# A change to a kernel

A Trainium2 kernel in raw Bass. Each change is traced through the code before it is run; then its result is given, and at the end why.

## The inputs

From the reference program:

~~~python
kernel_name = 'mk_cond_seq_d1_seqx_r4_5a38b0'
_drawn_inputs = setup_inputs
def setup_inputs(seed: int=0):
    np.random.seed(seed)
    _w = jnp.asarray
    def _rec_inputs():
        import jax
        import jax.numpy as jnp
        _rk = jax.random.key(seed)
        x = -0.0003929 + 0.9999 * jax.random.normal(jax.random.fold_in(_rk, 1), (16, 256, 256), jnp.float32)
        _lenS = 256 - jax.random.randint(jax.random.fold_in(_rk, 7), (16,), 0, max(1, 256 // 4) + 1, jnp.int32)
        _lenS2 = 256 - jax.random.randint(jax.random.fold_in(_rk, 8), (16,), 0, max(1, 256 // 4) + 1, jnp.int32)
        cond_256 = -0.0209273 + 1.04763 * jax.random.normal(jax.random.fold_in(_rk, 11), (16, 64), jnp.float32)
        return (x, cond_256)
    x, cond_256 = _rec_inputs()
    def _L0_cond_setup():
        import jax, jax.numpy as jnp
        import numpy as np
        EPS = 1e-06
        def act_quant(x):
            scale = 127.0 / jnp.clip(jnp.max(jnp.abs(x), axis=-1, keepdims=True), 1e-05, None)
            return jnp.clip(jnp.round(x * scale), -128.0, 127.0) / scale
        def weight_quant(w):
            scale = 1.0 / jnp.clip(jnp.mean(jnp.abs(w)), 1e-05, None)
            return jnp.clip(jnp.round(w * scale), -1.0, 1.0) / scale
        key = jax.random.key(seed)
        k0, k1, k2, k3, k4 = jax.random.split(key, 5)
        B, S, D, FF, C = (4, 1024, 256, 1024, 64)
        return {'x': jax.random.normal(k0, (B, S, D), jnp.float32), 'cond': jax.random.normal(k1, (B, C), jnp.float32), 'norm_w': jax.random.normal(k2, (D, C), jnp.float32) * 0.02, 'up_w': jax.random.normal(k3, (2 * FF, D), jnp.float32) * 0.02, 'down_w': jax.random.normal(k4, (D, FF), jnp.float32) * 0.02}
    _L0_cond_all = _L0_cond_setup()
    _L0_cond_in = {k: v for k, v in _L0_cond_all.items() if k in ('norm_w', 'up_w', 'down_w')}
    del _L0_cond_all
    return {'x': x, 'cond_256': cond_256, 'L0_cond_norm_w': _L0_cond_in['norm_w'], 'L0_cond_up_w': _L0_cond_in['up_w'], 'L0_cond_down_w': _L0_cond_in['down_w']}
def setup_inputs(seed=0):
    import zlib
    import numpy as np
    out = dict(_drawn_inputs(seed))
    spreads = {}
    factors = {'cond_256': 8.0, 'L0_cond_norm_w': 8.0}
    for name, (base, spread) in spreads.items():
        noise = np.random.default_rng([zlib.crc32(name.encode()), seed]).standard_normal(out[name].shape)
        drawn = base * np.exp(spread * noise) if base else spread * noise
        out[name] = jnp.asarray(drawn.astype(out[name].dtype))
    for name, factor in factors.items():
        out[name] = (out[name] * factor).astype(out[name].dtype)
    return out
~~~

## The kernel

This version passes the check below.

~~~python
from contextlib import ExitStack
import concourse.bass as bass
from concourse import mybir
P = 128
F32 = mybir.dt.float32
F32R = mybir.dt.float32r
BF16 = mybir.dt.bfloat16
FP16 = mybir.dt.float16
I32 = mybir.dt.int32
ALU = mybir.AluOpType
ACT = mybir.ActivationFunctionType
AX = mybir.AxisListType
EPS = 1e-6
CLIP = 1e-5
QMAX = 127.0
ROUND = 1.5 * 2.0 ** 23
FP16_BIAS = 1536.0
ROUND_FP16 = ROUND + 0x6600
WARM_UP = 9
RSQRT_SEED = float(0x5F3759DF)
RSQRT_STEPS = 3
def gated_ffn(nc, x_rows, x_cols, cond_norm_t, up_t, down_t, out_rows):
    bodies, _, K, body_tokens = x_cols.shape
    batches, _, per_batch, D = x_rows.shape
    C = cond_norm_t.shape[0]
    UP_BLOCKS, BLOCK = up_t.shape[1], up_t.shape[3]
    HALVES = UP_BLOCKS // 2
    FF = HALVES * BLOCK
    FCH = FF // P
    TILES = body_tokens // P
    ROWS = TILES // per_batch
    TOK = per_batch * P
    assert K * P == D and FCH * P == FF and bodies * ROWS == batches
    with ExitStack() as ctx:
        def sb(name, shape, dt):
            return ctx.enter_context(nc.sbuf_tensor(name, shape, dt))
        def psum(name, shape, dt):
            return ctx.enter_context(nc.psum_tensor(name, shape, dt))
        def sem(name):
            return ctx.enter_context(nc.semaphore(name))
        x_sb = sb("x_sb", [P, batches, per_batch, D], F32)
        xt_sb = sb("xt_sb", [P, bodies, K, body_tokens], F32)
        up_sb = sb("up_sb", [P, UP_BLOCKS, K, BLOCK], F32)
        down_sb = sb("down_sb", [P, FCH, D], F32)
        cond_norm_sb = sb("cond_norm_sb", [C, batches + D], F32)
        cond_sb = cond_norm_sb[:, 0:batches]
        norm_sb = cond_norm_sb[:, batches:batches + D].rearrange("c (k p) -> c k p", k=K)
        up_hi = sb("up_hi", [P, UP_BLOCKS, K, BLOCK], F32R)
        up_lo = sb("up_lo", [P, UP_BLOCKS, K, BLOCK], F32R)
        xs_hi = sb("xs_hi", [P, ROWS, K, TOK], F32R)
        xs_lo = sb("xs_lo", [P, ROWS, K, TOK], F32R)
        down_round = sb("down_round", [P, FCH, D], F32)
        down_abs = sb("down_abs", [P, FCH, D], F32)
        down_q = sb("down_q", [P, FCH, D], BF16)
        h_q = sb("h_q", [P, 2, FCH, P], BF16)
        gelu = sb("gelu", [P, HALVES, BLOCK], F32)
        h = sb("h", [P, 2, FF + 2], F32)
        h_round = sb("h_round", [P, 2, FF], F32)
        h_int = sb("h_int", [P, 2, FF], BF16)
        scale_sb = sb("scale_sb", [P, K, batches], F32)
        ones = sb("ones", [P, P], F32)
        round_bias = sb("round_bias", [P, 1], F32)
        last_round_bias = sb("last_round_bias", [P, 1], F32)
        ident = sb("ident", [P, P], FP16)
        warm = sb("warm", [P, BLOCK], BF16)
        square = sb("square", [P, TILES, D], F32)
        sumsq = sb("sumsq", [P, TILES], F32)
        ms = sb("ms", [P, TILES], F32)
        rs = sb("rs", [P, TILES], F32)
        rs_quant = sb("rs_quant", [P, TILES], F32)
        rs_next = sb("rs_next", [P, TILES], F32)
        newton = sb("newton", [P, TILES], F32)
        absmax = sb("absmax", [P, 1], F32)
        rowmax = sb("rowmax", [P, 2], F32)
        inverse = sb("inverse", [P, 1], F32)
        quant = sb("quant", [P, 2], F32)
        dequant = sb("dequant", [P, 2], F32)
        down_sum = sb("down_sum", [P, 1], F32)
        down_mean = sb("down_mean", [P, 1], F32)
        down_scale = sb("down_scale", [P, 1], F32)
        down_factor = sb("down_factor", [P, 1], F32)
        LAST_PARTS = [slice(0, BLOCK // 2), slice(BLOCK // 2, BLOCK)]
        gate_ps = [psum(f"gate_ps{c}", [P, BLOCK], F32) for c in range(HALVES)]
        val_ps = [psum(f"val_ps{c}", [P, BLOCK], F32) for c in range(HALVES)]
        last_turn_ps = [ps[:, :].bitcast(FP16) for ps in gate_ps]
        setup_ps = psum("setup_ps", [P, 512], F32)
        last_val_ps = [val_ps[HALVES - 1], setup_ps]
        y_ps = [psum(f"y_ps{n}", [P, 512], F32) for n in range(2)]
        spare_ps = psum("spare_ps", [P, BLOCK], F32)
        first_ps = [[gate_ps[0], val_ps[0], gate_ps[1], val_ps[1]], [setup_ps, spare_ps, y_ps[0], y_ps[1]]]
        cond_loaded = sem("cond_loaded")
        up_loaded = [[sem(f"up_loaded{n}{k}") for k in range(K)] for n in range(UP_BLOCKS)]
        down_loaded = sem("down_loaded")
        xt_first_loaded = [sem(f"xt_first_loaded{k}") for k in range(K)]
        x_first_loaded = sem("x_first_loaded")
        xt_loaded = sem("xt_loaded")
        x_loaded = sem("x_loaded")
        stored = sem("stored")
        sp_passed = sem("sp_passed")
        pool_passed = sem("pool_passed")
        ones_ready = sem("ones_ready")
        bias_ready = sem("bias_ready")
        warm_ready = sem("warm_ready")
        ident_zero = sem("ident_zero")
        ident_ready = sem("ident_ready")
        scale_ps_ready = sem("scale_ps_ready")
        scale_ready = sem("scale_ready")
        up_hi_ready = sem("up_hi_ready")
        up_lo_ready = sem("up_lo_ready")
        down_sum_ready = sem("down_sum_ready")
        down_sum_ps_ready = sem("down_sum_ps_ready")
        down_step = sem("down_step")
        down_scale_ready = sem("down_scale_ready")
        down_round_ready = sem("down_round_ready")
        down_clip_ready = sem("down_clip_ready")
        down_q_ready = sem("down_q_ready")
        sumsq_ready = sem("sumsq_ready")
        ms_ready = sem("ms_ready")
        newton_step = sem("newton_step")
        rs_ready = sem("rs_ready")
        xs_hi_ready = sem("xs_hi_ready")
        xs_first_ready = sem("xs_first_ready")
        xs_ready = sem("xs_ready")
        gate_ready = sem("gate_ready")
        val_ready = sem("val_ready")
        gelu_ready = sem("gelu_ready")
        h_ready = sem("h_ready")
        absmax_ready = sem("absmax_ready")
        rowmax_ready = sem("rowmax_ready")
        inverse_ready = sem("inverse_ready")
        quant_ready = sem("quant_ready")
        dequant_ready = sem("dequant_ready")
        round_ready = sem("round_ready")
        h_int_ready = sem("h_int_ready")
        turned = [sem(f"turned{n}") for n in range(2)]
        y_ready = sem("y_ready")
        y_done = sem("y_done")
        last_val_ready = sem("last_val_ready")
        last_h_ready = sem("last_h_ready")
        last_rounded = [sem(f"last_rounded{c}") for c in range(HALVES)]
        last_turned = [sem(f"last_turned{c}") for c in range(HALVES)]
        last_h_q_ready = [sem(f"last_h_q_ready{c}") for c in range(HALVES)]
        block = ctx.enter_context(nc.Block())
        def wait_alone(engine, semaphore, value, passed):
            engine.wait_ge(semaphore, value)
            engine.sem_inc(passed, 1)
        def of_slot(i, j):
            return i * (TILES // 2) + j // 2
        def products(i, j, c, first):
            return c * 2 + j + 1 if first and j < 2 else (i * TILES + j) * HALVES + c + 1
        def before(i, j):
            return (i, j - 1) if j >= 1 else (i - 1, j - 1 + TILES)
        def two_before(i, j):
            return before(*before(i, j))
        @block.sync
        def _(sp):
            def load_body(i):
                sp.wait_ge(xt_loaded, 16 * i)
                sp.wait_ge(x_loaded, 16 * i)
                sp.dma_start(x_sb[:, bass.ds(i * ROWS, ROWS), :, :],
                             x_rows[bass.ds(i * ROWS, ROWS)].rearrange("b p j d -> p b j d"))\
                    .then_inc(x_loaded, 16)
                sp.dma_start(xt_sb[:, bass.ds(i, 1), :, :].rearrange("p o k t -> p (o k t)"),
                             x_cols[bass.ds(i, 1)].rearrange("o p k t -> p (o k t)"))\
                    .then_inc(xt_loaded, 16)
            def store_row(b):
                sp.wait_ge(y_done, (b + 1) * per_batch)
                sp.dma_start(out_rows[bass.ds(b, 1)].rearrange("o p j d -> (o p) (j d)"),
                             x_sb[:, bass.ds(b, 1), :, :].rearrange("p o j d -> p (o j d)")).then_inc(stored, 16)
            def turn(t, slot, reused):
                if reused:
                    wait_alone(sp, y_ready, t - 1, sp_passed)
                wait_alone(sp, h_int_ready, t + 1, sp_passed)
                sp.dma_start_transpose(h_q[:, slot, :, :], h_int[:, slot, :]).then_inc(turned[slot], 16)
            def body(i, first, load, last):
                for j in range(TILES):
                    if not (last and j == TILES - 1):
                        turn(i * TILES + j, j % 2, not (first and j < 2))
                    if j % per_batch == 1 and not (first and j == 1):
                        store_row(i * ROWS + j // per_batch - 1)
                    if load and j == 1:
                        load_body(i + 2)
            sp.dma_start(cond_norm_sb[:, :], cond_norm_t).then_inc(cond_loaded, 16)
            for n in range(UP_BLOCKS):
                for k in range(K):
                    if n == 0:
                        sp.dma_start(xt_sb[:, 0, k, 0:TOK], x_cols[0, :, k, 0:TOK]).then_inc(xt_first_loaded[k], 16)
                    sp.dma_start(up_sb[:, n, k, :], up_t[:, n, k, :]).then_inc(up_loaded[n][k], 16)
                if n == 0:
                    sp.dma_start(x_sb[:, 0, :, :], x_rows[0]).then_inc(x_first_loaded, 16)
            sp.dma_start(xt_sb[:, 0, :, TOK:body_tokens], x_cols[0, :, :, TOK:body_tokens]).then_inc(xt_loaded, 16)
            sp.dma_start(x_sb[:, 1, :, :], x_rows[1]).then_inc(x_loaded, 16)
            sp.dma_start(down_sb[:, :, :], down_t).then_inc(down_loaded, 16)
            load_body(1)
            body(0, True, True, False)
            with sp.Fori(1, bodies - 2) as i:
                body(i, False, True, False)
            body(bodies - 2, False, False, False)
            body(bodies - 1, False, False, True)
            for j in range(per_batch):
                sp.wait_ge(y_done, (batches - 1) * per_batch + j + 1)
                sp.dma_start(out_rows[batches - 1, :, j, :], x_sb[:, batches - 1, j, :]).then_inc(stored, 16)
            sp.wait_ge(stored, 16 * (batches - 1 + per_batch))
        @block.gpsimd
        def _(pool):
            def rsqrt(chain, tiles):
                v, y, w = ms[:, tiles], rs_next[:, tiles], newton[:, tiles]
                steps = 1 + 4 * RSQRT_STEPS
                nc.gpsimd.tensor_scalar(v, sumsq[:, tiles], 1.0 / D, EPS, ALU.mult, ALU.add).then_inc(ms_ready, 1)
                pool_wait(ms_ready, chain + 1)
                nc.gpsimd.tensor_scalar(y.bitcast(I32), v.bitcast(I32), -0.5, RSQRT_SEED, ALU.mult, ALU.add)\
                    .then_inc(newton_step, 1)
                for n in range(RSQRT_STEPS):
                    at = chain * steps + 4 * n
                    pool_wait(newton_step, at + 1)
                    nc.gpsimd.tensor_tensor(w, y, y, ALU.mult).then_inc(newton_step, 1)
                    pool_wait(newton_step, at + 2)
                    nc.gpsimd.tensor_tensor(w, w, v, ALU.mult).then_inc(newton_step, 1)
                    pool_wait(newton_step, at + 3)
                    nc.gpsimd.tensor_scalar(w, w, -0.5, 1.5, ALU.mult, ALU.add).then_inc(newton_step, 1)
                    pool_wait(newton_step, at + 4)
                    nc.gpsimd.tensor_tensor(y, w, y, ALU.mult).then_inc(newton_step, 1)
                pool_wait(newton_step, (chain + 1) * steps)
            def use_rs(tiles):
                nc.gpsimd.tensor_scalar(rs_quant[:, tiles], rs_next[:, tiles], QMAX, None, ALU.mult)\
                    .then_inc(rs_ready, 1)
                nc.gpsimd.tensor_copy(rs[:, tiles], rs_next[:, tiles]).then_inc(rs_ready, 1)
            def pool_wait(semaphore, value):
                wait_alone(pool, semaphore, value, pool_passed)
            nc.gpsimd.memset(round_bias[:, :], ROUND).then_inc(bias_ready, 1)
            nc.gpsimd.memset(last_round_bias[:, :], ROUND_FP16).then_inc(bias_ready, 1)
            nc.gpsimd.memset(warm[:, :], 0.0).then_inc(warm_ready, 1)
            nc.gpsimd.memset(ones[:, :], 1.0).then_inc(ones_ready, 1)
            nc.gpsimd.memset(ident[:, :], 0.0).then_inc(ident_zero, 1)
            pool.wait_ge(ident_zero, 1)
            nc.gpsimd.affine_select(out=ident[:, :], in_=ident[:, :], compare_op=ALU.not_equal, fill=1.0,
                                    base=0, pattern=[[-1, P]], channel_multiplier=1).then_inc(ident_ready, 1)
            early, late = slice(0, TILES // 2), slice(TILES // 2, TILES)
            pool.wait_ge(sumsq_ready, TILES // 2)
            rsqrt(0, early)
            use_rs(early)
            pool.wait_ge(sumsq_ready, TILES)
            rsqrt(1, late)
            use_rs(late)
            pool.wait_ge(down_loaded, 16)
            pool.wait_ge(down_scale_ready, 1)
            nc.gpsimd.tensor_scalar(down_round[:, :, :], down_sb[:, :, :], down_scale[:, :], ROUND,
                                    ALU.mult, ALU.add).then_inc(down_round_ready, 1)
            with pool.Fori(1, bodies) as i:
                pool_wait(sumsq_ready, (i + 1) * TILES)
                rsqrt(i + 1, slice(0, TILES))
                pool_wait(quant_ready, i * TILES - TILES // 2)
                use_rs(early)
                pool_wait(quant_ready, i * TILES)
                use_rs(late)
        @block.tensor
        def _(pe):
            def parts(b_slot, j):
                tokens = slice((j % per_batch) * P, (j % per_batch + 1) * P)
                for k in range(K):
                    yield k, xs_hi[:, b_slot, k, tokens], up_hi
                    yield k, xs_hi[:, b_slot, k, tokens], up_lo
                    yield k, xs_lo[:, b_slot, k, tokens], up_hi
            def first_products():
                for n in range(UP_BLOCKS):
                    for k in range(K):
                        if n == 0:
                            pe.wait_ge(xs_first_ready, k + 1)
                        pe.wait_ge(up_hi_ready, n * K + k + 1)
                        for j in range(2):
                            out, tokens = first_ps[j][n], slice(j * P, (j + 1) * P)
                            nc.tensor.matmul(out[:, :], xs_hi[:, 0, k, tokens], up_hi[:, n, k, :],
                                             start=(k == 0), stop=False)
                            nc.tensor.matmul(out[:, :], xs_lo[:, 0, k, tokens], up_hi[:, n, k, :],
                                             start=False, stop=False)
                        pe.wait_ge(up_lo_ready, n * K + k + 1)
                        for j in range(2):
                            out, tokens = first_ps[j][n], slice(j * P, (j + 1) * P)
                            mm = nc.tensor.matmul(out[:, :], xs_hi[:, 0, k, tokens], up_lo[:, n, k, :],
                                                  start=False, stop=(k == K - 1))
                            if k == K - 1:
                                mm.then_inc(val_ready if n % 2 else gate_ready, 1)
            def up_product(out, j, n, columns, done):
                every = list(parts(j // per_batch, j))
                for m, (k, x_part, up_part) in enumerate(every):
                    mm = nc.tensor.matmul(out[:, 0:columns.stop - columns.start], x_part, up_part[:, n, k, columns],
                                          start=(m == 0), stop=(m == len(every) - 1))
                mm.then_inc(done, 1)
            def gate_half(i, j, c, first):
                pe.wait_ge(gelu_ready, HALVES * (0 if first and j == 2 else i * TILES + j - 1) + c + 1)
                up_product(gate_ps[c], j, 2 * c, slice(0, BLOCK), gate_ready)
            def val_half(i, j, c, first):
                pe.wait_ge(h_ready, HALVES * (0 if first and j == 2 else i * TILES + j - 1) + c + 1)
                up_product(val_ps[c], j, 2 * c + 1, slice(0, BLOCK), val_ready)
            def last_val_half():
                c = HALVES - 1
                pe.wait_ge(h_ready, HALVES * (bodies * TILES - 1))
                for out, part in zip(last_val_ps, LAST_PARTS):
                    up_product(out, TILES - 1, 2 * c + 1, part, last_val_ready)
            def down_product(i, j, reused):
                t, slot = i * TILES + j, j % 2
                pe.wait_ge(turned[slot], 16 * (of_slot(i, j) + 1))
                if reused:
                    pe.wait_ge(y_done, t - 1)
                for n in range(FCH):
                    mm = nc.tensor.matmul(y_ps[slot][:, 0:D], h_q[:, slot, n, :], down_q[:, n, :],
                                          start=(n == 0), stop=(n == FCH - 1))
                mm.then_inc(y_ready, 1)
            def body(i, first, last):
                for j in range(2 if first else 0, TILES):
                    if j % per_batch == 0:
                        pe.wait_ge(xs_ready, i * ROWS + j // per_batch)
                    gate_half(i, j, 0, first)
                    if first and j == 2:
                        pe.wait_ge(ones_ready, 1)
                        pe.wait_ge(down_sum_ready, 1)
                        pe.wait_ge(gelu_ready, HALVES + 1)
                        nc.tensor.matmul(setup_ps[:, 0:1], ones[:, :], down_sum[:, :], start=True, stop=True)\
                            .then_inc(down_sum_ps_ready, 1)
                    val_half(i, j, 0, first)
                    gate_half(i, j, 1, first)
                    if not first:
                        down_product(*two_before(i, j), True)
                    if last and j == TILES - 1:
                        last_val_half()
                    else:
                        val_half(i, j, 1, first)
                    if first:
                        if j == 2:
                            pe.wait_ge(down_q_ready, 1)
                            pe.wait_ge(gelu_ready, 2 * HALVES)
                        else:
                            pe.wait_ge(h_ready, 2 * HALVES)
                        down_product(0, j - 2, False)
            pe.wait_ge(cond_loaded, 16)
            for k in range(K):
                mm = nc.tensor.matmul(setup_ps[:, k * batches:(k + 1) * batches], norm_sb[:, k, :], cond_sb,
                                      start=True, stop=True)
            mm.then_inc(scale_ps_ready, 1)
            pe.wait_ge(warm_ready, 1)
            for n in range(WARM_UP):
                nc.tensor.matmul(y_ps[0][:, :], warm[:, 0:P], warm[:, :], start=True, stop=True)
            pe.wait_ge(scale_ready, 1)
            first_products()
            body(0, True, False)
            with pe.Fori(1, bodies - 1) as i:
                body(i, False, False)
            body(bodies - 1, False, True)
            down_product(bodies - 1, TILES - 2, True)
            pe.wait_ge(ident_ready, 1)
            slot = (TILES - 1) % 2
            low = h_round[:, slot, :].bitcast(FP16).rearrange("p (f two) -> p f two", two=2)[:, :, 0]
            half = FCH // HALVES
            for c in (1, 0):
                pe.wait_ge(last_rounded[c], 1)
                for n in range(half):
                    f = c * half + n
                    mm = nc.tensor.transpose(last_turn_ps[c][:, n * P:(n + 1) * P], low[:, f * P:(f + 1) * P],
                                             ident[:, :])
                mm.then_inc(last_turned[c], 1)
            pe.wait_ge(y_done, bodies * TILES - 2)
            for c in (1, 0):
                pe.wait_ge(last_h_q_ready[c], 1)
                for n in range(half):
                    f = c * half + n
                    mm = nc.tensor.matmul(y_ps[slot][:, 0:D], h_q[:, slot, f, :], down_q[:, f, :],
                                          start=(f == half), stop=(f == half - 1))
            mm.then_inc(y_ready, 1)
        @block.scalar
        def _(act):
            def sum_of_squares(i, j):
                row = x_sb[:, bass.ds(i * ROWS + j // per_batch, 1), j % per_batch, :]\
                    .rearrange("p o d -> p (o d)")
                nc.scalar.activation(square[:, j, :], row, ACT.Square,
                                     accum_out=sumsq[:, j:j + 1]).then_inc(sumsq_ready, 1)
            def gelu_half(i, j, c, first):
                t = i * TILES + j
                act.wait_ge(gate_ready, products(i, j, c, first))
                if c == 0 and j in (0, TILES // 2):
                    act.wait_ge(rs_ready, 4 * i + (2 if j == 0 else 4))
                if not (first and j == 0):
                    act.wait_ge(h_ready, HALVES * (t - 1) + c + 1)
                gate = first_ps[j][2 * c] if first and j < 2 else gate_ps[c]
                nc.scalar.activation(gelu[:, c, :], gate[:, :], ACT.Gelu,
                                     scale=rs[:, j:j + 1]).then_inc(gelu_ready, 1)
            def round_rows(t, slot, reused):
                act.wait_ge(quant_ready, t + 1)
                if reused:
                    act.wait_ge(h_int_ready, t - 1)
                nc.scalar.activation(h_round[:, slot, :], h[:, slot, 0:FF], ACT.Identity,
                                     scale=quant[:, slot:slot + 1], bias=round_bias[:, :])\
                    .then_inc(round_ready, 1)
            def body(i, first, last):
                for j in range(TILES):
                    t = i * TILES + j
                    if j == 2 and not last:
                        act.wait_ge(x_loaded, 16 * (i + 2))
                        act.wait_ge(ms_ready, i + 2)
                    gelu_half(i, j, 0, first)
                    if first and j == 1:
                        act.wait_ge(x_loaded, 16)
                        for n in range(TILES // 2, TILES):
                            sum_of_squares(i, n)
                        act.wait_ge(down_loaded, 16)
                        nc.scalar.activation(down_abs[:, :, :], down_sb[:, :, :], ACT.Abs,
                                             accum_out=down_sum[:, :]).then_inc(down_sum_ready, 1)
                    if not (first and j == 0):
                        round_rows(t - 1, (j - 1) % 2, not (first and j < 3))
                    if j == 2 and not last:
                        for n in range(TILES):
                            sum_of_squares(i + 1, n)
                    gelu_half(i, j, 1, first)
                    if first and j == 1:
                        act.wait_ge(down_clip_ready, 1)
                        nc.scalar.activation(down_q[:, :, :], down_round[:, :, :], ACT.Copy, bias=-ROUND)\
                            .then_inc(down_q_ready, 1)
            act.wait_ge(bias_ready, 1)
            nc.scalar.activation(gelu[:, 0, 0:1], round_bias[:, :], ACT.Gelu)
            for n in range(UP_BLOCKS):
                for k in range(K):
                    act.wait_ge(up_loaded[n][k], 16)
                    nc.scalar.activation(up_hi[:, n, k, :], up_sb[:, n, k, :], ACT.Copy).then_inc(up_hi_ready, 1)
                if n == 0:
                    act.wait_ge(x_first_loaded, 16)
                    for j in range(TILES // 2):
                        sum_of_squares(0, j)
            body(0, True, False)
            with act.Fori(1, bodies - 1) as i:
                body(i, False, False)
            body(bodies - 1, False, True)
            last = bodies * TILES - 1
            slot = last % 2
            act.wait_ge(quant_ready, last + 1)
            act.wait_ge(h_int_ready, last - 1)
            nc.scalar.activation(h_round[:, slot, 0:BLOCK], h[:, slot, 0:BLOCK], ACT.Identity,
                                 scale=quant[:, slot:slot + 1], bias=last_round_bias[:, :])\
                .then_inc(last_rounded[0], 1)
            act.wait_ge(last_turned[0], 1)
            act.wait_ge(y_ready, last - 1)
            nc.scalar.activation(h_q[:, slot, 0:FCH // HALVES, :].rearrange("p n t -> p (n t)"),
                                 last_turn_ps[0][:, 0:BLOCK], ACT.Copy, bias=-FP16_BIAS)\
                .then_inc(last_h_q_ready[0], 1)
        @block.vector
        def _(dve):
            def scaled_parts(i, row, reused):
                b = i * ROWS + row
                if reused:
                    dve.wait_ge(xt_loaded, 16 * (i + 1))
                if reused:
                    dve.wait_ge(val_ready, (b - ROWS + 1) * per_batch * HALVES)
                tokens = slice(row * TOK, (row + 1) * TOK)
                for k in range(K):
                    xt = xt_sb[:, bass.ds(i, 1), k, tokens].rearrange("p o t -> p (o t)")
                    nc.vector.tensor_scalar(xs_hi[:, row, k, :], xt, scale_sb[:, k, bass.ds(b, 1)], None, ALU.mult)\
                        .then_inc(xs_hi_ready, 1)
                for k in range(K):
                    xt = xt_sb[:, bass.ds(i, 1), k, tokens].rearrange("p o t -> p (o t)")
                    dve.wait_ge(xs_hi_ready, b * K + k + 1)
                    ins = nc.vector.scalar_tensor_tensor(xs_lo[:, row, k, :], xt, scale_sb[:, k, bass.ds(b, 1)],
                                                         xs_hi[:, row, k, :].bitcast(F32), ALU.mult, ALU.subtract)
                ins.then_inc(xs_ready, 1)
            def first_scaled_parts(k):
                dve.wait_ge(xt_first_loaded[k], 16)
                xt, scale = xt_sb[:, 0, k, 0:TOK], scale_sb[:, k, 0:1]
                nc.vector.tensor_scalar(xs_hi[:, 0, k, :], xt, scale, None, ALU.mult).then_inc(xs_hi_ready, 1)
                dve.wait_ge(xs_hi_ready, k + 1)
                nc.vector.scalar_tensor_tensor(xs_lo[:, 0, k, :], xt, scale, xs_hi[:, 0, k, :].bitcast(F32),
                                               ALU.mult, ALU.subtract).then_inc(xs_first_ready, 1)
            def h_half(i, j, c, first):
                t = i * TILES + j
                slot = j % 2
                columns = slice(c * BLOCK, (c + 1) * BLOCK)
                dve.wait_ge(val_ready, products(i, j, c, first))
                dve.wait_ge(gelu_ready, HALVES * t + c + 1)
                if c == 0 and not (first and j < 2):
                    dve.wait_ge(round_ready, t - 1)
                val = first_ps[j][2 * c + 1] if first and j < 2 else val_ps[c]
                nc.vector.tensor_tensor(h[:, slot, columns], val[:, :], gelu[:, c, :], ALU.mult)\
                    .then_inc(h_ready, 1)
                dve.wait_ge(h_ready, HALVES * t + c + 1)
                if c == 0:
                    nc.vector.tensor_reduce(h[:, slot, FF:FF + 1], h[:, slot, columns], AX.X, ALU.max,
                                            apply_absolute_value=True).then_inc(absmax_ready, 1)
                else:
                    dve.wait_ge(absmax_ready, HALVES * t + 1)
                    nc.vector.tensor_reduce(absmax[:, :], h[:, slot, BLOCK:FF + 1], AX.X, ALU.max,
                                            apply_absolute_value=True).then_inc(absmax_ready, 1)
            def last_h_half():
                slot = (TILES - 1) % 2
                t = bodies * TILES - 1
                dve.wait_ge(gelu_ready, HALVES * (t + 1))
                for n, part in enumerate(LAST_PARTS):
                    columns = slice(BLOCK + part.start, BLOCK + part.stop)
                    dve.wait_ge(last_val_ready, n + 1)
                    nc.vector.tensor_tensor(h[:, slot, columns], last_val_ps[n][:, 0:part.stop - part.start],
                                            gelu[:, 1, part], ALU.mult)\
                        .then_inc(last_h_ready, 1)
                    dve.wait_ge(last_h_ready, 2 * n + 1)
                    if n == 0:
                        nc.vector.tensor_reduce(h[:, slot, FF + 1:FF + 2], h[:, slot, columns], AX.X, ALU.max,
                                                apply_absolute_value=True).then_inc(last_h_ready, 1)
                    else:
                        dve.wait_ge(absmax_ready, HALVES * t + 1)
                        nc.vector.tensor_reduce(absmax[:, :], h[:, slot, columns.start:FF + 2], AX.X, ALU.max,
                                                apply_absolute_value=True).then_inc(absmax_ready, 1)
            def row_factors(i, j):
                t = i * TILES + j
                slot = j % 2
                dve.wait_ge(absmax_ready, HALVES * (t + 1))
                nc.vector.tensor_scalar(rowmax[:, slot:slot + 1], absmax[:, :], rs[:, j:j + 1], CLIP,
                                        ALU.mult, ALU.max)\
                    .then_inc(rowmax_ready, 1)
                if j in (0, TILES // 2):
                    dve.wait_ge(rs_ready, 4 * i + (2 if j == 0 else 4))
                dve.wait_ge(rowmax_ready, t + 1)
                nc.vector.reciprocal(inverse[:, :], rowmax[:, slot:slot + 1]).then_inc(inverse_ready, 1)
                dve.wait_ge(inverse_ready, t + 1)
                nc.vector.tensor_tensor(quant[:, slot:slot + 1], rs_quant[:, j:j + 1], inverse[:, :], ALU.mult)\
                    .then_inc(quant_ready, 1)
            def row_results(t, slot):
                nc.vector.tensor_scalar(dequant[:, slot:slot + 1], rowmax[:, slot:slot + 1], down_factor[:, :],
                                        None, ALU.mult).then_inc(dequant_ready, 1)
            def integers(i, j, reused):
                t, slot = i * TILES + j, j % 2
                dve.wait_ge(round_ready, t + 1)
                if reused:
                    dve.wait_ge(turned[slot], 16 * of_slot(i, j))
                nc.vector.tensor_scalar(h_int[:, slot, :], h_round[:, slot, :], -ROUND, None, ALU.add)\
                    .then_inc(h_int_ready, 1)
            def result(i, j):
                t = i * TILES + j
                row = x_sb[:, bass.ds(i * ROWS + j // per_batch, 1), j % per_batch, :]\
                    .rearrange("p o d -> p (o d)")
                dve.wait_ge(y_ready, t + 1)
                dve.wait_ge(dequant_ready, t + 1)
                nc.vector.scalar_tensor_tensor(row, y_ps[j % 2][:, 0:D], dequant[:, j % 2:j % 2 + 1], row,
                                               ALU.mult, ALU.add).then_inc(y_done, 1)
            def body(i, first, last):
                for j in range(TILES):
                    t = i * TILES + j
                    h_half(i, j, 0, first)
                    if first and j == 1:
                        down_weights_scale()
                    if not (first and j == 0):
                        integers(*before(i, j), not (first and j < 3))
                        row_results(t - 1, (j - 1) % 2)
                    if first and j == 1:
                        dve.wait_ge(down_round_ready, 1)
                        nc.vector.tensor_scalar(down_round[:, :, :], down_round[:, :, :], ROUND + 1.0, ROUND - 1.0,
                                                ALU.min, ALU.max).then_inc(down_clip_ready, 1)
                    if j == 0 and not first:
                        scaled_parts(i, 1, True)
                    if j == per_batch and not last:
                        scaled_parts(i + 1, 0, True)
                    if last and j == TILES - 1:
                        last_h_half()
                    else:
                        h_half(i, j, 1, first)
                    row_factors(i, j)
                    if last and j == TILES - 1:
                        slot = j % 2
                        dve.wait_ge(quant_ready, bodies * TILES)
                        dve.wait_ge(h_int_ready, bodies * TILES - 2)
                        nc.vector.tensor_scalar(h_round[:, slot, BLOCK:FF], h[:, slot, BLOCK:FF],
                                                quant[:, slot:slot + 1], ROUND_FP16, ALU.mult, ALU.add)\
                            .then_inc(last_rounded[1], 1)
                    if not (first and j < 2):
                        result(*two_before(i, j))
            def down_weights_scale():
                dve.wait_ge(down_sum_ps_ready, 1)
                nc.vector.tensor_scalar(down_mean[:, :], setup_ps[:, 0:1], 1.0 / (FF * D), CLIP, ALU.mult, ALU.max)\
                    .then_inc(down_step, 1)
                dve.wait_ge(down_step, 1)
                nc.vector.reciprocal(down_scale[:, :], down_mean[:, :]).then_inc(down_scale_ready, 1)
                nc.vector.tensor_scalar(down_factor[:, :], down_mean[:, :], 1.0 / QMAX, None, ALU.mult)\
                    .then_inc(down_step, 1)
                dve.wait_ge(down_step, 2)
            dve.wait_ge(scale_ps_ready, 1)
            nc.vector.tensor_scalar(scale_sb[:, :, :].rearrange("p k b -> p (k b)"), setup_ps[:, 0:K * batches],
                                    1.0, None, ALU.add).then_inc(scale_ready, 1)
            dve.wait_ge(scale_ready, 1)
            for n in range(UP_BLOCKS):
                for k in range(K):
                    if n == 0:
                        first_scaled_parts(k)
                    dve.wait_ge(up_hi_ready, n * K + k + 1)
                    nc.vector.tensor_tensor(up_lo[:, n, k, :], up_sb[:, n, k, :], up_hi[:, n, k, :].bitcast(F32),
                                            ALU.subtract).then_inc(up_lo_ready, 1)
            dve.wait_ge(xt_loaded, 16)
            scaled_parts(0, 1, False)
            body(0, True, False)
            with dve.Fori(1, bodies - 1) as i:
                body(i, False, False)
            body(bodies - 1, False, True)
            last = bodies * TILES - 1
            dve.wait_ge(y_done, last - 1)
            row_results(last, last % 2)
            dve.wait_ge(last_turned[1], 1)
            dve.wait_ge(y_ready, last - 1)
            nc.vector.tensor_scalar(h_q[:, last % 2, FCH // HALVES:FCH, :].rearrange("p n t -> p (n t)"),
                                    last_turn_ps[1][:, 0:BLOCK], -FP16_BIAS, None, ALU.add)\
                .then_inc(last_h_q_ready[1], 1)
            result(bodies - 1, TILES - 2)
            result(bodies - 1, TILES - 1)
def kernel(x, cond_256, L0_cond_norm_w, L0_cond_up_w, L0_cond_down_w):
    import numpy as np
    import concourse.bacc as bacc
    from concourse.bass_utils import run_bass_kernel_spmd
    x, cond, norm_w, up_w, down_w = (np.asarray(a) for a in (x, cond_256, L0_cond_norm_w, L0_cond_up_w,
                                                             L0_cond_down_w))
    batches, seq, d = x.shape
    ff = down_w.shape[1]
    per_batch, k, half, body_rows = seq // P, d // P, ff // 2, 2
    x_rows = x.reshape(batches, P, per_batch, d)
    x_cols = x_rows.reshape(batches // body_rows, body_rows, P, per_batch, k, P).transpose(0, 5, 4, 1, 3, 2)
    x_cols = x_cols.reshape(batches // body_rows, P, k, body_rows * seq)
    up_t = up_w.reshape(2, 2, half, k, P)[::-1].transpose(4, 1, 0, 3, 2).reshape(P, 4, k, half)
    down_t = down_w.reshape(d, ff // P, P).transpose(2, 1, 0)
    cond_norm_t = np.concatenate([cond.T, norm_w.T], axis=1)
    arrays = {"x_rows": x_rows, "x_cols": x_cols, "cond_norm_t": cond_norm_t, "up_t": up_t, "down_t": down_t}
    arrays = {name: np.ascontiguousarray(a) for name, a in arrays.items()}
    nc = bacc.Bacc("TRN2", target_bir_lowering=False, num_devices=1)
    args = [nc.dram_tensor(name, a.shape, mybir.dt.from_np(a.dtype), kind="ExternalInput").ap()
            for name, a in arrays.items()]
    out = nc.dram_tensor("y_rows", x_rows.shape, F32, kind="ExternalOutput").ap()
    gated_ffn(nc, *args, out)
    r = run_bass_kernel_spmd(nc, [arrays], core_ids=[0])
    return r.results[0]["y_rows"].reshape(batches, seq, d)
~~~

## The check

Each version is built for the chip and then run in the instruction-level simulator with its race detector on. The run must end, and the outputs must be finite and agree with the reference within bounds. A version can fail by a data race, a semaphore race, a deadlock, NaN or inf, wrong values, a read of memory that it has not written, or a refusal by the build. The simulator fills memory that was never written with NaN and refuses most reads of bytes that still belong to an earlier tile. The race detector takes semaphore waits and drains, with what follows from them, as order. Queue order serves between TensorE's matmuls and transposes, except in the row-tile case below; on another engine it does not order a compute instruction's write after an earlier compute instruction's read, whatever the distance. It also counts as data races, when nothing orders them, two engines on one PSUM bank and 32-partition quadrant, reads included; two matmuls from different row tiles of one tiling mode into one bank and quadrant; and two Pool instructions in which different Q7 cores both read or both write the same 16 partitions, the cores being counted from each operand's start partition. A wait on an engine's compute instruction covers its earlier compute instructions. Most reads of SBUF or PSUM bytes last written under another tensor's name are refused, padding included.

## Change 1, to the kernel above

~~~diff
--- before.py
+++ after.py
@@ -16,7 +16,7 @@
 ROUND = 1.5 * 2.0 ** 23
 FP16_BIAS = 1536.0
 ROUND_FP16 = ROUND + 0x6600
-WARM_UP = 9
+WARM_UP = 4, 7
 RSQRT_SEED = float(0x5F3759DF)
 RSQRT_STEPS = 3
 def gated_ffn(nc, x_rows, x_cols, cond_norm_t, up_t, down_t, out_rows):
@@ -227,9 +227,9 @@
                 nc.gpsimd.tensor_copy(rs[:, tiles], rs_next[:, tiles]).then_inc(rs_ready, 1)
             def pool_wait(semaphore, value):
                 wait_alone(pool, semaphore, value, pool_passed)
+            nc.gpsimd.memset(warm[:, :], 0.0).then_inc(warm_ready, 1)
             nc.gpsimd.memset(round_bias[:, :], ROUND).then_inc(bias_ready, 1)
             nc.gpsimd.memset(last_round_bias[:, :], ROUND_FP16).then_inc(bias_ready, 1)
-            nc.gpsimd.memset(warm[:, :], 0.0).then_inc(warm_ready, 1)
             nc.gpsimd.memset(ones[:, :], 1.0).then_inc(ones_ready, 1)
             nc.gpsimd.memset(ident[:, :], 0.0).then_inc(ident_zero, 1)
             pool.wait_ge(ident_zero, 1)
@@ -261,6 +261,9 @@
                     yield k, xs_hi[:, b_slot, k, tokens], up_hi
                     yield k, xs_hi[:, b_slot, k, tokens], up_lo
                     yield k, xs_lo[:, b_slot, k, tokens], up_hi
+            def warm_up(count):
+                for n in range(count):
+                    nc.tensor.matmul(y_ps[0][:, :], warm[:, 0:P], warm[:, :], start=True, stop=True)
             def first_products():
                 for n in range(UP_BLOCKS):
                     for k in range(K):
@@ -319,27 +322,27 @@
                             .then_inc(down_sum_ps_ready, 1)
                     val_half(i, j, 0, first)
                     gate_half(i, j, 1, first)
+                    if first and j == TILES - 1:
+                        pe.wait_ge(down_q_ready, 1)
+                        pe.wait_ge(gelu_ready, 2 * HALVES)
+                        down_product(0, 0, False)
                     if not first:
                         down_product(*two_before(i, j), True)
                     if last and j == TILES - 1:
                         last_val_half()
                     else:
                         val_half(i, j, 1, first)
-                    if first:
-                        if j == 2:
-                            pe.wait_ge(down_q_ready, 1)
-                            pe.wait_ge(gelu_ready, 2 * HALVES)
-                        else:
-                            pe.wait_ge(h_ready, 2 * HALVES)
-                        down_product(0, j - 2, False)
+                    if first and j == TILES - 1:
+                        pe.wait_ge(h_ready, 2 * HALVES)
+                        down_product(0, 1, False)
+            pe.wait_ge(warm_ready, 1)
+            warm_up(WARM_UP[0])
             pe.wait_ge(cond_loaded, 16)
             for k in range(K):
                 mm = nc.tensor.matmul(setup_ps[:, k * batches:(k + 1) * batches], norm_sb[:, k, :], cond_sb,
                                       start=True, stop=True)
             mm.then_inc(scale_ps_ready, 1)
-            pe.wait_ge(warm_ready, 1)
-            for n in range(WARM_UP):
-                nc.tensor.matmul(y_ps[0][:, :], warm[:, 0:P], warm[:, :], start=True, stop=True)
+            warm_up(WARM_UP[1])
             pe.wait_ge(scale_ready, 1)
             first_products()
             body(0, True, False)
@@ -397,10 +400,11 @@
                         act.wait_ge(x_loaded, 16 * (i + 2))
                         act.wait_ge(ms_ready, i + 2)
                     gelu_half(i, j, 0, first)
-                    if first and j == 1:
+                    if first and j == 0:
                         act.wait_ge(x_loaded, 16)
                         for n in range(TILES // 2, TILES):
                             sum_of_squares(i, n)
+                    if first and j == 1:
                         act.wait_ge(down_loaded, 16)
                         nc.scalar.activation(down_abs[:, :, :], down_sb[:, :, :], ACT.Abs,
                                              accum_out=down_sum[:, :]).then_inc(down_sum_ready, 1)
@@ -541,6 +545,9 @@
                     h_half(i, j, 0, first)
                     if first and j == 1:
                         down_weights_scale()
+                    if first and j == TILES - 1:
+                        result(0, 0)
+                        dve.wait_ge(y_done, 1)
                     if not (first and j == 0):
                         integers(*before(i, j), not (first and j < 3))
                         row_results(t - 1, (j - 1) % 2)
@@ -564,7 +571,7 @@
                         nc.vector.tensor_scalar(h_round[:, slot, BLOCK:FF], h[:, slot, BLOCK:FF],
                                                 quant[:, slot:slot + 1], ROUND_FP16, ALU.mult, ALU.add)\
                             .then_inc(last_rounded[1], 1)
-                    if not (first and j < 2):
+                    if not (first and j < 3):
                         result(*two_before(i, j))
             def down_weights_scale():
                 dve.wait_ge(down_sum_ps_ready, 1)
~~~

### Trace

1. Hunks in order, with batches 16, bodies 8, TILES 4, K 2, HALVES 2, UP_BLOCKS 4, FCH 8.
 - `WARM_UP` becomes the tuple (4, 7).
 - The Pool memset of `warm` moves ahead of the two bias memsets (`warm_ready`, `bias_ready`).
 - PE gains `warm_up(count)`, which writes `y_ps[0]`.
 - In the first body, `down_product(0,0)` moves from the end of j=2 into j=3 between `gate_half(…,1)` and `val_half(…,1)`. `down_product(0,1)` stays at the end of j=3.
 - PE setup runs 4 warm matmuls, the `cond` matmuls into `setup_ps`, then 7 warm matmuls.
 - ACT: `sum_of_squares(0,2..3)` moves from j=1 to j=0 (`square`, `sumsq`, `x_loaded`).
 - DVE: `result(0,0)` moves from the end of j=2 to j=3 after `h_half(0,3,0)`, followed by a wait on `y_done` 1 (`dequant`, `y_ps[0]`, `x_sb`).

2. Pool order. `warm_ready` has one increment and PE waits for 1, so `warm` is written before its first read. ACT waits `bias_ready` 1. Both increments come from Pool, `round_bias` first, so value 1 still means `round_bias`. `last_round_bias` is read only at the very end, after ACT has waited on many later Pool increments such as `rs_ready`, and a wait on an engine's compute instruction covers its earlier compute instructions. All the memsets start at partition 0 on distinct tensors, so no two Q7 cores meet on a partition range.

3. Warm matmuls. `warm_up(WARM_UP[0])` and `warm_up(WARM_UP[1])` index a tuple, and no other use of the name is left. The output is [128,512] fp32, one bank. Could they disturb another user of `y_ps[0]`? The next writer is `first_products`, n=2, j=1, on PE, with `start=(k == 0)`. Matmuls complete in program order, and those into `y_ps[0]` all use full row tiles. No other engine reads `y_ps[0]` before `gate_ready` from that product. DVE's early read is of `setup_ps`, a different bank, after `scale_ps_ready`. The scale matmuls keep their `cond_loaded` wait, and nothing in PE's warm-up depends on them.

4. ACT j=0. The order is `gelu_half(0,0,0)`, then `x_loaded` 16, two squares, then `gelu_half(0,0,1)`. Who supplies `x_loaded` 16? SP's `dma_start(x_sb[:, 1, :, :], …)`, issued before any SP wait on compute. `load_body(1)` cannot add to the semaphore before SP itself passes 16, so the value 16 is unambiguous. No cycle arises.
 `sumsq` columns 2 and 3 are written here, while Pool's `early` slice reads columns 0 and 1, so the bytes are disjoint. Pool then waits for `sumsq_ready` 4, of which 1–2 came in the setup loop and 3–4 here. Both chains run in the same Pool order, giving `ms_ready` 1 and 2, and `rs_ready` 2 and 4. ACT at j=2 waits `ms_ready` 2 before the body-1 squares overwrite `sumsq`. `square[:, n]` for n=2,3 has no earlier writer.

5. PE's first body, followed by numbers.
 - j=2: `xs_ready` 1; gate c0 waits gelu 1; the sum matmul waits gelu 3; val c0 waits h 1; gate c1 waits gelu 2; val c1 waits h 2.
 - j=3: gate c0 waits gelu 5; val c0 waits h 5; gate c1 waits gelu 6; then `down_q_ready` 1, gelu 4, and `down_product(0,0,False)` with `turned[0]` 16; then val c1 waits h 6; then h 4 and `down_product(0,1,False)` with `turned[1]` 16.
 Is `y_ps[0]` free for the first down product? Its former content is `first_ps[1][2]`, read by ACT as gelu number 4, and gelu 4 is waited for. `y_ps[1]` is `first_ps[1][3]`, read by DVE as h number 4, and h 4 is waited for. `down_q` is complete at `down_q_ready` before either product.

6. Does the removed j=2 wait leave something open? After it the old first body issued, besides the two down products, only j=3 gate and val products, each of which has its own gelu or h wait on its own bank. `setup_ps` is not rewritten until the last body. Nothing leaned on the removed waits.

7. Deadlock around DVE j=3. `h_half(0,3,0)` needs val 7, gelu 7 and round 2. `result(0,0)` then needs `y_ready` 1. PE's path there needs gelu 6, which ACT issues at j=2 after `round_rows(1)`. That gelu needs gate 6 and h 4, both already behind DVE. `turned[0]` 16 needs `h_int_ready` 1, produced by DVE at j=1. `down_q` needs the clip, also DVE j=1. None needs anything DVE issues after `result(0,0)`, so it completes. Then `y_done` 1 is met by that instruction itself.
 Next, `integers(0,2,True)` needs round 3 (ACT j=3: quant 3, h_int 1, both present) and `turned[0]` 16. `h_half(0,3,1)` needs val 8, whose PE wait h 6 is past. `result(0,1)` needs `y_ready` 2, which PE gives after val 8. The chain closes.

8. SP. `turn(2)` now waits later for `y_ready` 1, then `h_int_ready` 3. DVE reaches that integer pass after `result(0,0)`, which itself needs only `y_ready` 1 from another engine. `turn(3)` needs y 2 and h_int 4; the latter comes in body 1, j=0, after `h_half(1,0,0)`. PE for that half does not first need `turned[1]` 32. `store_row(0)` waits `y_done` 2, both rows done. `h_q[0]` is overwritten only after `y_ready` 1, hence after its reader.

9. `dequant` slot 0. Suspicion: `row_results(2,0)` at j=3 writes the column that `result(0,0)` has just read, and a bare VectorE queue is not an order for the detector. The line between them, `dve.wait_ge(y_done, 1)`, is met only by that read's completion. The value read is tile 0's, since the slot's only earlier write was at j=1. Slot 1 is written at j=2 and read at the end of j=3. Its next write, `row_results(3,1)`, follows `h_half(1,0,0)`, whose own `h_ready` 9 wait covers the read.

10. Result counts: j=3 gives `result(0,0)` early and `result(0,1)` at the end, since `not (first and j < 3)` drops j=2. Body 1, j=0 gives `result(0,2)`. `y_done` rises 1, 2, 3 in order. In body 1 PE's `down_product(0,2,True)` waits `y_done` 1, then (0,3) waits 2, so each y bank has been read. `x_sb` tile 0 was loaded before its square, and ACT's later gelu increments carry that load to DVE. The square's read is ordered before the DVE write in the same way.

11. The other work keeps its guards: `scaled_parts(1,0,True)` at j=2 waits val 4, and `scaled_parts(1,1,True)` waits val 8. The later bodies are unaltered, because every new branch is under `first`.

12. Weighing: no fault was found. The riskiest new access is the `dequant` slot 0 rewrite after the delayed `result(0,0)`, closed by `dve.wait_ge(y_done, 1)`. Second is the reuse of `y_ps[0]`, closed by the gelu 4 wait. The forecast is that the version passes.

Verdict before the run: it passes the check (chance of passing: 94 in 100).

### Result

The version passed the check.

## Why change 1 passed

A near version failed with a data race:

~~~text
RaceCondition: Single-core race (core 0)
WRITE(dequant) without proper synchronization with prior op READ(dequant) which is DVE instruction #53, but this WRITE is only synchronized with DVE instructions through #51.
Prior Instruction I-1376 : DVE TensorScalarPtr wait:S[dequant_ready]>=1 out=[dt.float32@x_sb_set:[[8192, 128], [1, 256]]] in=[dt.float32@y_ps0_set:[[512, 128], [1, 256]], dt.float32@dequant_set:[[2, 128], [1, 1]], dt.float32@x_sb_set:[[8192, 128], [1, 256]]] op0=AluOpType.mult reverse0=False op1=AluOpType.add reverse1=False apply_transpose=False is_tensor_scalar_addr=False is_scalar_tensor_tensor=True is_tensor_tensor_scan=False negate_second_output=False  update:S[y_done]++1
[cut]
~~~

From that version to this one:

~~~diff
--- before.py
+++ after.py
@@ -548,4 +548,5 @@
                     if first and j == TILES - 1:
                         result(0, 0)
+                        dve.wait_ge(y_done, 1)
                     if not (first and j == 0):
                         integers(*before(i, j), not (first and j < 3))
~~~

The tightest spot is `dequant` slot 0. The change puts `result(0, 0)`, which reads it, directly before the `integers(...)` and `row_results(t - 1, (j - 1) % 2)` of j=3, which rewrite it for tile 2. By the stated check, queue order on VectorE does not order a write after an earlier read. `integers` waits on `round_ready` and `turned[0]`, and neither wait covers `result(0, 0)`. The added `dve.wait_ge(y_done, 1)` does: that read's own increment is the first on `y_done`.

The near version lacks only that line. Its message names the DVE read #53, whose `y_ps0_set` input and `dequant_ready` >= 1 wait match `result(0, 0)`, and says the write is synchronized only through #51. The write's call is not named, and is likely `row_results(2, 0)`.

In the kernel before the change, `result(0, 0)` stood at the end of j=2. `h_half(0, 3, 0)` then followed with its wait on `h_ready` 7, whose producer is later on the same engine, so that wait covered the read.

PSUM reuse also holds: `down_product(0, 0, False)` waits for `gelu_ready` 4, the read of `y_ps[0]`, and `down_product(0, 1, False)` for `h_ready` 4, the read of `y_ps[1]`.

On a chip. No chip run of this version is shown, and a pass in the simulator leaves that open.

The trace in hindsight. The forecast was right. Step 9 decided it: it asked about the slot 0 rewrite and closed it with `dve.wait_ge(y_done, 1)`, the line whose absence the near run reports as a race. Step 5 closed the later reuse of both y banks, and step 7 the new DVE wait for `y_ready` 1. The pass agrees with the deadlock reasoning of steps 7 and 8 and the counts of step 10. No step rested on left-out lines.

To carry over. When a VectorE read of a small double-buffered scalar is moved later, next to the instruction that rewrites its slot, check that between the two stands an explicit drain, or a wait that is met by that read's completion or a later compute instruction's on the same engine, or by another engine's increment that follows its wait on one of these. A wait that lay between them at the old place may now stand before the read.
